# A change to a kernel

A Trainium2 kernel in raw Bass. Each change is traced through the code before it is run; then its result is given, and at the end why.

## The inputs

The reference program's inputs, by name, type and shape:

~~~text
x: float32 [64, 64, 256]
ctx_2048: float32 [64, 64, 256]
mask_1xSxS2_ff0: float32 [1, 64, 64]
L0_attn_W_in: float32 [256, 1288]
L0_attn_conv_w: float32 [768, 4]
L0_attn_conv_b: float32 [768]
L0_attn_dt_bias: float32 [8]
L0_attn_A_log: float32 [8]
L0_attn_D_param: float32 [8]
L0_attn_norm_w: float32 [512]
L0_attn_W_out: float32 [512, 256]
L0_xattn_Wq: float32 [256, 2048]
L0_xattn_bq: float32 [2048]
L0_xattn_Wk: float32 [256, 512]
L0_xattn_bk: float32 [512]
L0_xattn_Wv: float32 [256, 512]
L0_xattn_bv: float32 [512]
L0_xattn_Wo: float32 [2048, 256]
L0_xattn_qn_w: float32 [128]
L0_xattn_kn_w: float32 [128]
L0_ffn_w_gate: float32 [1024, 256]
L0_ffn_w_up: float32 [1024, 256]
L0_ffn_w_down: float32 [256, 1024]
L0_ffn_ln_weight: float32 [1024]
~~~

## The kernel

This version passes the check below. Parts that the changes do not touch are left out, as marked.

~~~python
from contextlib import ExitStack
import numpy as np
import concourse.bass as bass
from concourse import mybir
F32 = mybir.dt.float32
BF16 = mybir.dt.bfloat16
F32R = mybir.dt.float32r
ACT = mybir.ActivationFunctionType
ALU = mybir.AluOpType
AX = mybir.AxisListType
P = 128
SEQ = 64
D = 256
DC = D // P
PKW = 32
NG = P // PKW
DI = 512
NHM = 8
HP = DI // NHM
NCH = (DI + 2 * P) // P
XCH = DI // P
TAPS = 4
LN_EPS = 1e-5
NH, NKV, HD = 16, 4, 128
NPAIR = NH // 2
RMS_EPS = 1e-6
FF = 1024
FC = FF // P
QMAX = 127.0
QUANT_EPS = 1e-5
ROUND = 1.5 * 2.0 ** 23
ATANH = (0.33333320, 0.20003780, 0.14118310, 0.13425749)
LOG = 10
class Step:
    def __init__(self, sem, rate, k):
        self.sem, self.rate, self.k = sem, rate, k
def after(eng, step, tiles):
    if not isinstance(tiles, int) or tiles > 0:
        eng.wait_ge(step.sem, tiles * step.rate - (step.rate - step.k - 1))
def count(eng, step, value):
    if not isinstance(value, int) or value > 0:
        eng.wait_ge(step.sem, value)
def bcast(ap, shape):
    return ap.to_broadcast(shape)
def decoder_layer(nc, x, ctx_2048, mask, W_in, conv_w, conv_b, dt_bias, A_log, D_param, norm_w, W_out,
                  Wq, bq, Wk, bk, Wv, bv, Wo, qn_w, kn_w, w_gate, w_up, w_down, ln_weight, out):
    B = x.shape[0]
    TILES = B * SEQ // P
# ... lines 49 to 51 left out
    with ExitStack() as ctx:
        def sb(name, shape, dt=F32):
            return ctx.enter_context(nc.sbuf_tensor(name, shape, dt))
        def sem(name):
            return ctx.enter_context(nc.semaphore(name))
# ... lines 57 to 66 left out
        nw = sb("nw", [P, XCH])
        dtb = sb("dtb", [P, NHM])
        a_neg = sb("a_neg", [P, NHM])
        d_ch = sb("d_ch", [P, XCH])
        wq = sb("wq", [P, DC, NH * HD])
        wk_hi = sb("wk_hi", [P, DC, NKV * HD], F32R)
# ... lines 73 to 91 left out
        x1 = sb("x1", [P, D])
        m_st = sb("m_st", [P, 6])
        m_mv = sb("m_mv", [P, 4])
        m_xn = sb("m_xn", [P, D])
        m_xnT = sb("m_xnT", [P, DC, P])
        xc = sb("xc", [P, NCH, P])
        th = sb("th", [P, NCH, P])
        dts = sb("dts", [P, 12, NHM])
        later_r = sb("later_r", [P, P], F32R)
        dtA_hi = sb("dtA_hi", [P, NHM], F32R)
        dtA_lo = sb("dtA_lo", [P, NHM])
        seg_hi = sb("seg_hi", [P, NHM, SEQ], F32R)
        seg_lo = sb("seg_lo", [P, NHM, SEQ], F32R)
        decay = sb("decay", [P, NHM, SEQ])
        gm = sb("gm", [P, SEQ])
        mbd = sb("mbd", [P, NHM, P])
        xdt = sb("xdt", [P, NHM, HP])
        yT = sb("yT", [P, XCH, P])
        zs = sb("zs", [P, XCH, P])
        m_sq = sb("m_sq", [P, XCH, P])
        ssy = sb("ssy", [P, 3])
        c_in = sb("c_in", [P, D])
        x_x = sb("x_x", [P, D])
        x2 = sb("x2", [P, D])
        x_st = sb("x_st", [P, 6])
        x_mv = sb("x_mv", [P, 4])
        x_xn = sb("x_xn", [P, D])
        xcT = sb("xcT", [P, 2 * DC, P])
        c_hi = sb("c_hi", [P, DC, P], F32R)
        c_lo = sb("c_lo", [P, DC, P], F32R)
        kb = sb("kb", [P, NKV, HD])
# ... lines 123 to 148 left out
        h_sq = sb("h_sq", [P, FF])
        wv = h_sq[:].rearrange("p (c n) -> p c n", c=DC)
        w_stage = [qT[:].rearrange("p a h s -> p (a h s)"), q2[:].rearrange("p a h s -> p (a h s)"),
                   oT[:].rearrange("p h a s -> p (h a s)")]
        w_tern = [hl[:].bitcast(BF16), h[:].bitcast(BF16), hl[:].bitcast(BF16)]
        h_qb = sb("h_qb", [P, FF], BF16)
        h_qT = sb("h_qT", [P, FC, P], BF16)
        bank = [ctx.enter_context(nc.psum_tensor(f"bank{n}", [P, 512], F32)) for n in range(8)]
        M0, M1, M2, X0, X1, X2, F0, F1 = bank
        names = """p_waited v_waited g_waited sp_waited a_waited x_loaded c_loaded out_stored
          w_in_l w_conv w_skip w_out_l w_small w_q_l w_attn w_kv w_gate_l w_up_l w_down_l
          c_memset c_ident c_select c_later c_consts p_exp p_scaled p_wout p_qk p_hi p_lo
          q_sum q_tot q_step q_bf q_t q_evac
          xm_loaded m_stats+m_mean m_veps+m_rstd m_xn m_T m_xnT m_X2+m_Z+m_X1 m_tapb+m_tapa
          m_raw+m_rl+m_nabs m_u m_up+m_rec+m_ratio m_log m_dt+m_dtA m_dAh+m_dAl m_Rh+m_Rl m_seg m_E m_tz m_zs
          m_tap m_convb+m_conva m_tb+m_ta m_bc+m_xs m_G m_Gm+m_Ma m_Xtr m_Xdt
          m_Y m_y+m_yf m_sq m_ssy m_v4+m_ry m_out m_x1
          x_copy x_stats+x_mean x_veps+x_rstd x_xn x_T x_TT x_K+x_V x_kb+x_vb x_ksq x_kss x_kv+x_rk+x_kh
          x_chi+x_clo x_KT x_kT x_Q0+x_Q1+x_Q2+x_Q3 x_qb1 x_qb0+x_qb2+x_qb3 x_sq0+x_sq1+x_sq2+x_sq3 x_ss x_ssc x_ssT x_qv x_rq
          x_S0+x_S1 x_scaled0+x_scaled1 x_masked0+x_masked1 x_mx0+x_mx1 x_less0+x_less1 x_ex0+x_ex1
          x_sum0+x_inv0+x_sum1+x_inv1 x_p0+x_p1 x_PT0+x_PT1 x_pT0+x_pT1 x_O0+x_O1
          x_oT00+x_oT01+x_oT10+x_oT11 x_out x_x2
          f_copy f_stats+f_mean f_veps+f_rstd f_xn f_am+f_am2+f_r+f_s f_q1+f_q2 f_T f_qTc
          f_G0+f_U0+f_G1+f_U1 f_t0+f_t1 f_g0+f_h0+f_g1+f_h1 f_ss f_hl f_amh f_cs
          f_su+f_c+f_cc+f_css+f_var+f_rr+f_crr f_max+f_inv+f_dq+f_qs f_hq1+f_hq2 f_HT f_hT f_out f_x3""".split()
        s = {}
        for group in names:
            parts = group.split("+")
            shared = sem(group.replace("+", "_"))
            for k, part in enumerate(parts):
                s[part] = Step(shared, len(parts), k)
        x_Q = [s["x_Q0"], s["x_Q1"], s["x_Q2"], s["x_Q3"]]
        x_qb = [s["x_qb0"], s["x_qb1"], s["x_qb2"], s["x_qb3"]]
        x_q2 = [s["x_sq0"], s["x_sq1"], s["x_sq2"], s["x_sq3"]]
        x_S, x_s1, x_s2 = [s["x_S0"], s["x_S1"]], [s["x_scaled0"], s["x_scaled1"]], [s["x_masked0"], s["x_masked1"]]
        x_mx, x_s4, x_ex = [s["x_mx0"], s["x_mx1"]], [s["x_less0"], s["x_less1"]], [s["x_ex0"], s["x_ex1"]]
        x_sum, x_inv, x_p = [s["x_sum0"], s["x_sum1"]], [s["x_inv0"], s["x_inv1"]], [s["x_p0"], s["x_p1"]]
        x_PT, x_pT = [s["x_PT0"], s["x_PT1"]], [s["x_pT0"], s["x_pT1"]]
        x_O = [s["x_O0"], s["x_O1"]]
        x_oT = [[s["x_oT00"], s["x_oT01"]], [s["x_oT10"], s["x_oT11"]]]
        x_PTbank = [X1, F1]
        x_Obank = [[X2, X1], [X0, F1]]
        x_Qbank = [X0, X1, X2, X0]
        W_CONV, W_SKIP, W_SMALL, W_ATTN = 4, 3, 6, 3
        block = ctx.enter_context(nc.Block())
        def tiles(i):
            return [i + 2 - k if 0 <= i + 2 - k < TILES else None for k in range(7)]
        @block.sync
        def _(sp):
            def row(v, n):
                return v.rearrange("(o n) -> o n", o=1).to_broadcast([P, n])
            sp.dma_start(x_in[:], x_t[0]).then_inc(s["x_loaded"].sem, 16)
            sp.dma_start(w_in[:], W_in.rearrange("(c p) n -> p c n", p=P)).then_inc(s["w_in_l"].sem, 16)
            sp.dma_start(cw[:], conv_w.rearrange("(j p) w -> p j w", p=P)).then_inc(s["w_conv"].sem, 16)
            sp.dma_start(a_neg[:], row(A_log, NHM)).then_inc(s["w_conv"].sem, 16)
            sp.dma_start(dtb[:], row(dt_bias, NHM)).then_inc(s["w_conv"].sem, 16)
            sp.dma_start(cb[:], conv_b.rearrange("(j p) -> p j", p=P), allow_slow_non_contiguous=True).then_inc(s["w_conv"].sem, 16)
            for u in range(2):
                sp.dma_start(d_ch[u * HP:(u + 1) * HP, :],
                             D_param.rearrange("(j u) -> u j", u=2)[u:u + 1].to_broadcast([HP, XCH]),
                             allow_slow_non_contiguous=True).then_inc(s["w_skip"].sem, 16)
            sp.dma_start(nw[:], norm_w.rearrange("(j p) -> p j", p=P), allow_slow_non_contiguous=True).then_inc(s["w_skip"].sem, 16)
            sp.dma_start(w_out[:], W_out.rearrange("(j p) n -> p j n", p=P)).then_inc(s["w_out_l"].sem, 16)
            sp.dma_start(c_in[:], ctx_t[0]).then_inc(s["c_loaded"].sem, 16)
            def load_x(t):
                after(sp, s["m_xn"], t)
                sp.sem_inc(s["sp_waited"].sem, 1)
                count(sp, s["x_loaded"], t * 16)
                sp.sem_inc(s["sp_waited"].sem, 1)
                sp.dma_start(x_in[:], x_t[t]).then_inc(s["x_loaded"].sem, 16)
            def load_xm(t):
                after(sp, s["m_x1"], t)
                sp.sem_inc(s["sp_waited"].sem, 1)
                count(sp, s["xm_loaded"], t * 16)
                sp.sem_inc(s["sp_waited"].sem, 1)
                sp.dma_start(x_m[:], x_t[t]).then_inc(s["xm_loaded"].sem, 16)
            def load_ctx(t):
                after(sp, s["x_T"], t)
                sp.sem_inc(s["sp_waited"].sem, 1)
                count(sp, s["c_loaded"], t * 16)
                sp.sem_inc(s["sp_waited"].sem, 1)
                sp.dma_start(c_in[:], ctx_t[t]).then_inc(s["c_loaded"].sem, 16)
            def store(t):
                after(sp, s["f_x3"], t + 1)
                sp.sem_inc(s["sp_waited"].sem, 1)
                count(sp, s["out_stored"], t * 16)
                sp.sem_inc(s["sp_waited"].sem, 1)
                sp.dma_start(out_t[t], x3[:]).then_inc(s["out_stored"].sem, 16)
            def body(i):
                if not isinstance(i, int) or i + 2 < TILES:
                    load_x(i + 2)
                if not isinstance(i, int) or i < TILES:
                    load_xm(i)
                if not isinstance(i, int) or 0 < i < TILES:
                    load_ctx(i)
                if not isinstance(i, int) or i > 3:
                    store(i - 4)
# ... lines 246 to 249 left out
            sp.dma_start(wq[:], Wq.rearrange("(c p) n -> p c n", p=P)).then_inc(s["w_q_l"].sem, 16)
            sp.dma_start(bqT[:], bq.rearrange("(h p) -> p h", p=P), allow_slow_non_contiguous=True).then_inc(s["w_small"].sem, 16)
            sp.dma_start(qk_w[:, 0:1], qn_w.rearrange("(p o) -> p o", o=1)).then_inc(s["w_small"].sem, 16)
            sp.dma_start(qk_w[:, 1:2], kn_w.rearrange("(p o) -> p o", o=1)).then_inc(s["w_small"].sem, 16)
# ... lines 254 to 258 left out
            sp.dma_start(wo[:], Wo.rearrange("(h p) n -> p h n", p=P)).then_inc(s["w_attn"].sem, 16)
            for i in range(1, 5):
                body(i)
            with sp.Fori(5, TILES - 2) as i:
                body(i)
            for i in range(TILES - 2, TILES + 4):
                body(i)
            sp.wait_ge(s["out_stored"].sem, 16 * TILES)
        @block.gpsimd
        def _(pool):
            g = nc.gpsimd
            g.memset(ident[:], 0.0).then_inc(s["c_memset"].sem, 1)
            g.memset(ones[:], 1.0).then_inc(s["c_memset"].sem, 1)
            g.memset(minus_half[:], -0.5).then_inc(s["c_memset"].sem, 1)
            g.memset(pick[:], 0.0).then_inc(s["c_memset"].sem, 1)
            g.memset(mbd[:], 0.0).then_inc(s["c_memset"].sem, 1)
            pool.wait_ge(s["c_memset"].sem, 5)
            g.affine_select(out=ident[:], in_=ident[:], compare_op=ALU.not_equal, fill=1.0, base=0,
                            pattern=[[-1, P]], channel_multiplier=1).then_inc(s["c_ident"].sem, 1)
            g.affine_select(out=pick[:], in_=pick[:], compare_op=ALU.not_equal, fill=1.0, base=0,
                            pattern=[[1, 3], [-1, PKW]], channel_multiplier=0).then_inc(s["c_ident"].sem, 1)
            g.affine_select(out=later[:], in_=ones[:], compare_op=ALU.is_ge, fill=0.0,
                            base=-1, pattern=[[-1, P]], channel_multiplier=1).then_inc(s["c_select"].sem, 1)
            g.affine_select(out=upper[:], in_=ones[:], compare_op=ALU.is_ge, fill=0.0,
                            base=0, pattern=[[1, P]], channel_multiplier=-1).then_inc(s["c_select"].sem, 1)
            pool.wait_ge(s["c_ident"].sem, 2)
            g.tensor_copy(identb[:], ident[:]).then_inc(s["c_ident"].sem, 1)
            pool.wait_ge(s["c_ident"].sem, 3)
            pool.wait_ge(s["c_select"].sem, 5)
            g.memset(f_c[:], 0.0).then_inc(s["c_consts"].sem, 1)
            pool.wait_ge(s["w_conv"].sem, 16 * W_CONV)
            g.tensor_scalar(cw[:], cw[:], 0.5, None, ALU.mult).then_inc(s["p_scaled"].sem, 1)
# ... lines 291 to 293 left out
            def ready(step, tiles):
                after(pool, step, tiles)
                pool.sem_inc(s["g_waited"].sem, 1)
            def inv_sqrt(t, variance, veps, done, mv, eps):
                ready(variance, t + 1)
                g.tensor_scalar(mv[:, 2:3], mv[:, 1:2], eps, None, ALU.add).then_inc(veps.sem, 1)
                after(pool, veps, t + 1)
                g.tensor_tensor(mv[:, 3:4], mv[:, 2:3], minus_half[:, 0:1], ALU.pow).then_inc(done.sem, 1)
            def m_norm(t):
                inv_sqrt(t, s["m_mean"], s["m_veps"], s["m_rstd"], m_mv, LN_EPS)
            def m_dt_log(t):
                r, z = dts[:, 5, :], dts[:, 6, :]
                lo, hi, z2, r2 = dts[:, 7, :], dts[:, 10, :], dts[:, 3, :], dts[:, 4, :]
                ready(s["m_ratio"], t + 1)
                g.tensor_tensor(z, r, r, ALU.mult).then_inc(s["m_log"].sem, 1)
                count(pool, s["m_log"], t * LOG + 1)
                g.tensor_tensor(z2, z, z, ALU.mult).then_inc(s["m_log"].sem, 1)
                g.tensor_scalar(lo, z, ATANH[1], ATANH[0], ALU.mult, ALU.add).then_inc(s["m_log"].sem, 1)
                g.tensor_scalar(hi, z, ATANH[3], ATANH[2], ALU.mult, ALU.add).then_inc(s["m_log"].sem, 1)
                g.tensor_tensor(r2, r, r, ALU.add).then_inc(s["m_log"].sem, 1)
                count(pool, s["m_log"], t * LOG + 5)
                g.tensor_tensor(hi, hi, z2, ALU.mult).then_inc(s["m_log"].sem, 1)
                count(pool, s["m_log"], t * LOG + 6)
                g.tensor_tensor(lo, lo, hi, ALU.add).then_inc(s["m_log"].sem, 1)
                count(pool, s["m_log"], t * LOG + 7)
                g.tensor_tensor(lo, lo, z, ALU.mult).then_inc(s["m_log"].sem, 1)
                count(pool, s["m_log"], t * LOG + 8)
                g.tensor_tensor(lo, lo, r2, ALU.mult).then_inc(s["m_log"].sem, 1)
                count(pool, s["m_log"], t * LOG + 9)
                g.tensor_tensor(lo, lo, r2, ALU.add).then_inc(s["m_log"].sem, 1)
                count(pool, s["m_log"], t * LOG + 10)
                after(pool, s["m_rl"], t + 1)
                g.tensor_tensor(dts[:, 11, :], lo, dts[:, 8, :], ALU.add).then_inc(s["m_dt"].sem, 1)
                after(pool, s["m_dt"], t + 1)
                g.tensor_tensor(dts[:, 9, :], dts[:, 11, :], a_neg[:], ALU.mult).then_inc(s["m_dtA"].sem, 1)
                after(pool, s["m_Rl"], t)
                g.tensor_tensor(dtA_hi[:], dts[:, 11, :], a_neg[:], ALU.mult).then_inc(s["m_dAh"].sem, 1)
                after(pool, s["m_dtA"], t + 1)
                after(pool, s["m_dAh"], t + 1)
                g.tensor_tensor(dtA_lo[:], dts[:, 9, :], dtA_hi[:].bitcast(F32), ALU.subtract).then_inc(s["m_dAl"].sem, 1)
            def m_decay_in(t):
                after(pool, s["m_dAl"], t + 1)
                after(pool, s["m_seg"], t)
                g.tensor_tensor(seg_hi[:], bcast(causal[:, :].unsqueeze(1), [P, NHM, SEQ]),
                                bcast(dtA_hi[:].bitcast(F32).unsqueeze(2), [P, NHM, SEQ]), ALU.mult).then_inc(s["m_Rh"].sem, 1)
                g.tensor_tensor(seg_lo[:], bcast(causal[:, :].unsqueeze(1), [P, NHM, SEQ]),
                                bcast(dtA_lo[:].unsqueeze(2), [P, NHM, SEQ]), ALU.mult).then_inc(s["m_Rl"].sem, 1)
            def m_rms(t):
                ready(s["m_ssy"], t + 1)
                g.tensor_scalar(ssy[:, 1:2], ssy[:, 0:1], 1.0 / DI, 4.0 * LN_EPS, ALU.mult, ALU.add).then_inc(s["m_v4"].sem, 1)
                after(pool, s["m_v4"], t + 1)
                g.tensor_tensor(ssy[:, 2:3], ssy[:, 1:2], minus_half[:, 0:1], ALU.pow).then_inc(s["m_ry"].sem, 1)
            def x_norm(t):
                inv_sqrt(t, s["x_mean"], s["x_veps"], s["x_rstd"], x_mv, LN_EPS)
            def x_khat(t):
                ready(s["x_kss"], t + 1)
                g.tensor_scalar(kss[:, 1, :], kss[:, 0, :], 1.0 / HD, RMS_EPS, ALU.mult, ALU.add).then_inc(s["x_kv"].sem, 1)
                after(pool, s["x_kv"], t + 1)
                g.tensor_tensor(kss[:, 2, :], kss[:, 1, :], minus_half[:, 0:NKV], ALU.pow).then_inc(s["x_rk"].sem, 1)
                after(pool, s["x_rk"], t + 1)
                g.tensor_tensor(kb[:], kb[:], bcast(kss[:, 2, :].unsqueeze(2), [P, NKV, HD]),
                                ALU.mult).then_inc(s["x_kh"].sem, 1)
            def x_rms(t):
                after(pool, s["x_qv"], t + 1)
                g.tensor_tensor(rq[:, 1, :], rq[:, 0, :], minus_half[:, :], ALU.pow).then_inc(s["x_rq"].sem, 1)
            def x_split(t):
                after(pool, s["x_TT"], t + 1)
                ready(s["x_V"], t)
                g.tensor_copy(c_hi[:], xcT[:, DC:, :]).then_inc(s["x_chi"].sem, 1)
                after(pool, s["x_chi"], t + 1)
                g.tensor_tensor(c_lo[:], xcT[:, DC:, :], c_hi[:].bitcast(F32), ALU.subtract).then_inc(s["x_clo"].sem, 1)
            def x_mask(t, n):
                after(pool, x_s1[1], t + 1)
                g.tensor_tensor(pr_half[n], pr_half[n], bcast(mask2[:, :].unsqueeze(1), [P, NPAIR, SEQ]),
                                ALU.add).then_inc(x_s2[n].sem, 1)
            def x_sub(t, n):
                after(pool, x_mx[n], t + 1)
                g.tensor_tensor(pr_half[n], pr_half[n], bcast(mx[:, n, 0, :].unsqueeze(2), [P, NPAIR, SEQ]),
                                ALU.subtract).then_inc(x_s4[n].sem, 1)
            def x_prob(t, n):
                after(pool, x_inv[n], t + 1)
                g.tensor_tensor(pr_half[n], pr_half[n], bcast(mx[:, n, 2, :].unsqueeze(2), [P, NPAIR, SEQ]),
                                ALU.mult).then_inc(x_p[n].sem, 1)
            def f_norm(t):
                inv_sqrt(t, s["f_mean"], s["f_veps"], s["f_rstd"], f_mv, LN_EPS)
            def f_scales(t):
                ready(s["f_am2"], t + 1)
                g.tensor_scalar(f_sc[:, 5:6], f_c[:, 0:1], f_sc[:, 1:2], None, ALU.mult).then_inc(s["f_cs"].sem, 1)
                g.tensor_scalar(f_sc[:, 6:7], f_c[:, 1:2], f_sc[:, 1:2], None, ALU.mult).then_inc(s["f_su"].sem, 1)
                after(pool, s["f_cs"], t + 1)
                after(pool, s["f_su"], t + 1)
                g.tensor_tensor(f_sc[:, 7:8], f_sc[:, 5:6], f_sc[:, 6:7], ALU.mult).then_inc(s["f_c"].sem, 1)
# ... lines 386 to 397 left out
            def body(ms, mn, m, xa, xb, f, fb, first=None):
                if m is not None:
                    m_decay_in(m)
                if xa is not None:
                    x_norm(xa)
                if xb is not None:
                    x_mask(xb, 0)
                    x_mask(xb, 1)
                    x_sub(xb, 0)
                    x_sub(xb, 1)
                if f is not None:
                    f_norm(f)
                if xa is not None:
                    x_split(xa)
                if xb is not None:
                    x_prob(xb, 0)
                    x_prob(xb, 1)
                if first == 1:
                    pool.wait_ge(s["p_hi"].sem, 1)
                    g.tensor_tensor(wk_lo[:], wk, wk_hi[:].bitcast(F32), ALU.subtract).then_inc(s["p_lo"].sem, 1)
                    pool.wait_ge(s["p_hi"].sem, 2)
                    g.tensor_tensor(wv_lo[:], wv, wv_hi[:].bitcast(F32), ALU.subtract).then_inc(s["p_lo"].sem, 1)
                if f is not None:
                    f_scales(f)
                if ms is not None:
                    m_norm(ms)
                if m is not None:
                    m_rms(m)
                if xa is not None:
                    x_rms(xa)
                    x_khat(xa)
                if f is not None:
                    f_rms(f)
                if mn is not None:
                    m_dt_log(mn)
            m_norm(0)
            body(*tiles(-1))
            pool.wait_ge(s["w_out_l"].sem, 16)
            pool.wait_ge(s["w_skip"].sem, 16 * W_SKIP)
            g.tensor_tensor(w_out[:], w_out[:], bcast(nw[:, :].unsqueeze(2), [P, XCH, D]),
                            ALU.mult).then_inc(s["p_wout"].sem, 1)
            body(*tiles(0))
            pool.wait_ge(s["w_small"].sem, 16 * W_SMALL)
            g.tensor_tensor(qk_w[:, 2:3], qk_w[:, 0:1], qk_w[:, 1:2], ALU.mult).then_inc(s["p_qk"].sem, 1)
            pool.wait_ge(s["p_qk"].sem, 1)
            g.tensor_scalar(qk_w[:, 2:3], qk_w[:, 2:3], float(HD) ** -0.5, None, ALU.mult).then_inc(s["p_qk"].sem, 1)
            body(*tiles(1), first=1)
            pool.wait_ge(s["q_step"].sem, 9)
            g.tensor_scalar(f_c[:, 0:1], wmean[:, 0:1], 0.5 / QMAX, None, ALU.mult).then_inc(s["c_consts"].sem, 1)
            g.tensor_scalar(f_c[:, 1:2], wmean[:, 1:2], 1.0 / QMAX, None, ALU.mult).then_inc(s["c_consts"].sem, 1)
            g.tensor_scalar(f_c[:, 2:3], wmean[:, 2:3], 1.0 / QMAX, None, ALU.mult).then_inc(s["c_consts"].sem, 1)
            pool.wait_ge(s["c_consts"].sem, 4)
            for i in range(2, 5):
                body(*tiles(i))
# ... lines 452 to 456 left out
        def _(act):
# ... lines 458 to 461 left out
            def w_turned(n):
                for half in range(2):
                    act.wait_ge(s["q_t"].sem, 2 * n + half + 1)
                    w = (wgT, wuT, wdT)[n][:].rearrange("p a b -> p (a b)")
                    sc.copy(w[:, half * 1024:(half + 1) * 1024], (F0, F1)[half][:, :].bitcast(BF16)).then_inc(s["q_evac"].sem, 1)
            def x_keep(t):
                after(act, s["m_x1"], t + 1)
                after(act, s["x_x2"], t)
                sc.copy(x_x[:], x1[:]).then_inc(s["x_copy"].sem, 1)
            def f_keep(t):
                after(act, s["x_x2"], t + 1)
                after(act, s["f_x3"], t)
                sc.copy(x_f[:], x2[:]).then_inc(s["f_copy"].sem, 1)
            def m_xnT_copy(t):
                after(act, s["m_T"], t + 1)
                sc.copy(m_xnT[:], M0[:, 0:D].rearrange("p (c n) -> p c n", c=DC)).then_inc(s["m_xnT"].sem, 1)
            def m_dt_exp(t):
                after(act, s["m_nabs"], t + 1)
                sc.activation(dts[:, 2, :], dts[:, 1, :], ACT.Exp).then_inc(s["m_u"].sem, 1)
            def m_tap_bc(t):
                after(act, s["m_X2"], t + 1)
                after(act, s["m_raw"], t + 1)
                after(act, s["m_G"], t)
                for j in range(XCH, NCH):
                    last = sc.activation(xc[:, j, :], M0[:, (j - XCH) * P:(j - XCH + 1) * P], ACT.Identity,
                                         bias=cb[:, j:j + 1], scale=cw[:, j, TAPS - 1:TAPS])
                last.then_inc(s["m_tapb"].sem, 1)
# ... lines 489 to 495 left out
            def m_tanh_z(t):
                after(act, s["m_Z"], t + 1)
                after(act, s["m_yf"], t)
                sc.activation(zs[:], M1[:, :].rearrange("p (j n) -> p j n", j=XCH), ACT.Tanh, scale=0.5).then_inc(s["m_tz"].sem, 1)
            def m_tanh_bc(t):
                after(act, s["m_convb"], t + 1)
                sc.activation(th[:, XCH:NCH, :], xc[:, XCH:NCH, :], ACT.Tanh).then_inc(s["m_tb"].sem, 1)
            def m_tanh_x(t):
                after(act, s["m_conva"], t + 1)
                sc.activation(th[:, 0:XCH, :], xc[:, 0:XCH, :], ACT.Tanh).then_inc(s["m_ta"].sem, 1)
            def m_decay(t):
                after(act, s["m_seg"], t + 1)
                after(act, s["m_Ma"], t)
                sc.activation(decay[:], M1[:, :].rearrange("p (h l) -> p h l", h=NHM), ACT.Exp).then_inc(s["m_E"].sem, 1)
            def m_square(t):
                after(act, s["m_yf"], t + 1)
                after(act, s["m_ssy"], t)
                sc.activation(m_sq[:], yT[:], ACT.Square).then_inc(s["m_sq"].sem, 1)
            def x_T_copy(t):
                after(act, s["x_T"], t + 1)
                sc.copy(xcT[:], X2[:, :].rearrange("p (c n) -> p c n", c=2 * DC)).then_inc(s["x_TT"].sem, 1)
            def x_k_square(t):
                after(act, s["x_kb"], t + 1)
                sc.activation(ksq[:], kb[:], ACT.Square).then_inc(s["x_ksq"].sem, 1)
            def x_kT_copy(t):
                after(act, s["x_KT"], t + 1)
                sc.activation(kT[:], X2[:, :].rearrange("p (c n) -> p c n", c=NKV), ACT.Copy,
                              scale=qk_w[:, 2:3]).then_inc(s["x_kT"].sem, 1)
            def x_q_bias(t, g):
                after(act, x_Q[g], t + 1)
                for n in range(4):
                    last = sc.activation(qT[:, :, 4 * g + n, :], x_Qbank[g][:, n * P:(n + 1) * P].rearrange("p (a n) -> p a n", a=2),
                                         ACT.Identity, bias=bqT[:, 4 * g + n:4 * g + n + 1])
                last.then_inc(x_qb[g].sem, 1)
            def x_q_square(t, g):
                after(act, x_qb[g], t + 1)
                if g == 0:
                    after(act, s["x_ss"], t + 1)
                sc.activation(q2[:, :, 4 * g:4 * g + 4, :], qT[:, :, 4 * g:4 * g + 4, :], ACT.Square).then_inc(x_q2[g].sem, 1)
            def x_sums_copy(xa, m):
                after(act, s["x_ss"], (m if xa is None else xa + 1) + 1)
                sc.copy(ssr[:], M2[:, 0:2 * P]).then_inc(s["x_ssc"].sem, 1)
            def x_exp(t, n):
                after(act, x_s4[n], t + 1)
                sc.activation(pr_half[n], pr_half[n], ACT.Exp).then_inc(x_ex[n].sem, 1)
            def x_pT_copy(t, n):
                after(act, x_PT[n], t + 1)
                sc.copy(pT[:, 4 * n:4 * n + 4, :],
                        x_PTbank[n][:, :].rearrange("p (c n) -> p c n", c=4)).then_inc(x_pT[n].sem, 1)
            def x_o_copy(t, n, a):
                if (n, a) == (0, 0):
                    after(act, s["x_out"], t)
                after(act, x_O[n], t + 1)
                sc.copy(oT[:, 8 * n:8 * n + 8, a, :],
                        x_Obank[n][a][:, :].rearrange("p (h l) -> p h l", h=8)).then_inc(x_oT[n][a].sem, 1)
            def f_T_copy(t):
                after(act, s["f_T"], t + 1)
                sc.copy(f_qT[:], F0[:, 0:P].bitcast(BF16).rearrange("p (c n) -> p c n", c=DC)).then_inc(s["f_qTc"].sem, 1)
# ... lines 554 to 560 left out
            def f_square(t):
                after(act, s["f_h1"], t + 1)
                after(act, s["f_css"], t)
                sc.activation(h_sq[:], h[:], ACT.Square, accum_out=f_sc[:, 4:5]).then_inc(s["f_ss"].sem, 1)
            def f_hT_copy(t):
                after(act, s["f_HT"], t + 1)
                sc.copy(h_qT[:], F1[:, :].bitcast(BF16).rearrange("p (c n) -> p c n", c=FC)).then_inc(s["f_hT"].sem, 1)
# ... lines 568 to 653 left out
        def _(dve):
            v = nc.vector
            def statistics(t, src, st, mv, stats, mean):
                v.bn_stats(st[:], src).then_inc(stats.sem, 1)
                after(dve, stats, t + 1)
                dve.sem_inc(s["v_waited"].sem, 1)
                v.bn_aggr(mv[:, 0:2], st[:]).then_inc(mean.sem, 1)
            def normalise(t, src, mv, xn, rstd, done):
                after(dve, rstd, t + 1)
                v.tensor_scalar(xn[:], src, mv[:, 0:1], mv[:, 3:4], ALU.subtract, ALU.mult).then_inc(done.sem, 1)
            def m_spread(t):
                count(dve, s["x_loaded"], t * 16 + 16)
                v.bn_stats(m_st[:], x_in[:]).then_inc(s["m_stats"].sem, 1)
            def m_average(t):
                after(dve, s["m_stats"], t + 1)
                dve.sem_inc(s["v_waited"].sem, 1)
                v.bn_aggr(m_mv[:, 0:2], m_st[:]).then_inc(s["m_mean"].sem, 1)
            def m_norm(t):
                after(dve, s["m_T"], t)
                normalise(t, x_in[:], m_mv, m_xn, s["m_rstd"], s["m_xn"])
            def m_dt(t):
                after(dve, s["m_X2"], t + 1)
                v.tensor_tensor(dts[:, 0, :], M0[:, 2 * P:2 * P + NHM], dtb[:], ALU.add).then_inc(s["m_raw"].sem, 1)
                after(dve, s["m_raw"], t + 1)
                v.tensor_scalar(dts[:, 8, :], dts[:, 0, :], 0.0, None, ALU.max).then_inc(s["m_rl"].sem, 1)
# ... lines 679 to 687 left out
            def conv(t, bank, lo, hi, ready, done, base):
                after(dve, ready, t + 1)
                for back in range(1, TAPS):
                    if back > 1:
                        count(dve, s["m_tap"], t * 4 + base + back - 1)
                    for j in range(lo, hi):
                        o = xc[:, j, :].rearrange("p (a n) -> p a n", a=2)[:, :, back:]
                        src = bank[:, (j - lo) * P:(j - lo + 1) * P].rearrange("p (a n) -> p a n", a=2)[:, :, 0:SEQ - back]
                        last = v.scalar_tensor_tensor(out=o, in0=src, scalar=cw[:, j, TAPS - 1 - back:TAPS - back], in1=o,
                                                      op0=ALU.mult, op1=ALU.add)
                    last.then_inc((done if back == TAPS - 1 else s["m_tap"]).sem, 1)
            def m_conv_bc(t):
                conv(t, M0, XCH, NCH, s["m_tapb"], s["m_convb"], 0)
            def m_conv_x(t):
                conv(t, M2, 0, XCH, s["m_tapa"], s["m_conva"], 2)
            def m_silu_bc(t):
                after(dve, s["m_tb"], t + 1)
                v.scalar_tensor_tensor(out=xc[:, XCH:NCH, :], in0=th[:, XCH:NCH, :], scalar=1.0,
                                       in1=xc[:, XCH:NCH, :], op0=ALU.add, op1=ALU.mult).then_inc(s["m_bc"].sem, 1)
            def m_silu_x(t):
                after(dve, s["m_ta"], t + 1)
                v.scalar_tensor_tensor(out=xc[:, 0:XCH, :], in0=th[:, 0:XCH, :], scalar=1.0,
                                       in1=xc[:, 0:XCH, :], op0=ALU.add, op1=ALU.mult).then_inc(s["m_xs"].sem, 1)
            def m_silu_z(t):
                after(dve, s["m_tz"], t + 1)
                v.scalar_tensor_tensor(out=zs[:], in0=zs[:], scalar=1.0, in1=M1[:, :].rearrange("p (j n) -> p j n", j=XCH),
                                       op0=ALU.add, op1=ALU.mult).then_inc(s["m_zs"].sem, 1)
            def m_weights(t):
                after(dve, s["m_G"], t + 1)
                v.tensor_tensor(gm[:], M0[:, 320:320 + SEQ], causal[:], ALU.mult).then_inc(s["m_Gm"].sem, 1)
            def m_mix(t):
                after(dve, s["m_Gm"], t + 1)
                after(dve, s["m_E"], t + 1)
                v.tensor_tensor(mbd[0:SEQ, :, 0:SEQ], decay[0:SEQ, :, :],
                                bcast(gm[0:SEQ, :].unsqueeze(1), [SEQ, NHM, SEQ]), ALU.mult)
                v.tensor_tensor(mbd[SEQ:P, :, SEQ:P], decay[SEQ:P, :, :],
                                bcast(gm[SEQ:P, :].unsqueeze(1), [SEQ, NHM, SEQ]), ALU.mult).then_inc(s["m_Ma"].sem, 1)
            def m_xdt(t):
                after(dve, s["m_Xtr"], t + 1)
                after(dve, s["m_dt"], t + 1)
                v.tensor_tensor(xdt[:], M2[:, :].rearrange("p (h n) -> p h n", h=NHM), bcast(dts[:, 11, :].unsqueeze(2), [P, NHM, HP]),
                                ALU.mult).then_inc(s["m_Xdt"].sem, 1)
            def m_gate(t):
                after(dve, s["m_Y"], t + 1)
                after(dve, s["m_out"], t)
                after(dve, s["m_sq"], t)
                for j in range(XCH):
                    last = v.scalar_tensor_tensor(out=yT[:, j, :], in0=xc[:, j, :], scalar=d_ch[:, j:j + 1],
                                                  in1=M0[:, j * P:(j + 1) * P], op0=ALU.mult, op1=ALU.add)
                last.then_inc(s["m_y"].sem, 1)
                after(dve, s["m_y"], t + 1)
                v.tensor_tensor(yT[:], yT[:], zs[:], ALU.mult).then_inc(s["m_yf"].sem, 1)
            def m_total(t):
                after(dve, s["x_ssT"], t + 1)
                v.tensor_reduce(ssy[:, 0:1], M2[:, 2 * P:3 * P].rearrange("p (g r) -> p g r", g=NG)[:, :, 2],
                                AX.X, ALU.add).then_inc(s["m_ssy"].sem, 1)
            def m_residual(t):
                after(dve, s["m_out"], t + 1)
                after(dve, s["m_ry"], t + 1)
                count(dve, s["xm_loaded"], t * 16 + 16)
                after(dve, s["x_copy"], t)
                v.scalar_tensor_tensor(out=x1[:], in0=M2[:, 0:D], scalar=ssy[:, 2:3], in1=x_m[:],
                                       op0=ALU.mult, op1=ALU.add).then_inc(s["m_x1"].sem, 1)
            def x_stats(t):
                after(dve, s["m_x1"], t + 1)
                statistics(t, x1[:], x_st, x_mv, s["x_stats"], s["x_mean"])
            def x_norm(t):
                normalise(t, x1[:], x_mv, x_xn, s["x_rstd"], s["x_xn"])
            def x_kv(t):
                after(dve, s["x_K"], t + 1)
                v.tensor_tensor(kb[:].rearrange("p a b -> p (a b)"), X2[:, :], bk_r[:], ALU.add).then_inc(s["x_kb"].sem, 1)
            def x_vb_add(t):
                after(dve, s["x_V"], t + 1)
                v.tensor_tensor(vb[:], X0[:, :], bv_r[:], ALU.add).then_inc(s["x_vb"].sem, 1)
            def x_k_sum(t):
                after(dve, s["x_ksq"], t + 1)
                v.tensor_reduce(kss[:, 0, :], ksq[:], AX.X, ALU.add).then_inc(s["x_kss"].sem, 1)
            def x_q_bias(t, g):
                after(dve, x_Q[g], t + 1)
                v.tensor_tensor(qT[:, :, 4 * g:4 * g + 4, :].rearrange("p a h n -> p h a n"),
                                x_Qbank[g][:, :].rearrange("p (h a n) -> p h a n", h=4, a=2),
                                bcast(bqT[:, 4 * g:4 * g + 4].unsqueeze(2).unsqueeze(3), [P, 4, 2, SEQ]),
                                ALU.add).then_inc(x_qb[g].sem, 1)
            def x_q_mean(t):
                after(dve, s["x_ssT"], t + 2)
                v.tensor_scalar(rq[:, 0, :].rearrange("p (a r g) -> p a r g", a=2, r=2),
                                M2[:, 2 * P:4 * P].rearrange("p (a g r) -> p a r g", a=2, g=NG)[:, :, 0:2, :],
                                1.0 / HD, RMS_EPS, ALU.mult, ALU.add).then_inc(s["x_qv"].sem, 1)
            def x_scale(t, a):
                after(dve, x_S[a], t + 1)
                after(dve, s["x_rq"], t + 1)
                v.tensor_tensor(pr[:, :, a, :], (X0, X1)[a][:, :].rearrange("p (j e) -> p j e", j=NPAIR),
                                bcast(rq[:, 1, a * NPAIR:(a + 1) * NPAIR].unsqueeze(2), [P, NPAIR, SEQ]),
                                ALU.mult).then_inc(x_s1[a].sem, 1)
            def x_max(t, n):
                after(dve, x_s2[n], t + 1)
                v.tensor_reduce(mx[:, n, 0, :], pr_half[n], AX.X, ALU.max).then_inc(x_mx[n].sem, 1)
            def x_total(t, n):
                after(dve, x_ex[n], t + 1)
                v.tensor_reduce(mx[:, n, 1, :], pr_half[n], AX.X, ALU.add).then_inc(x_sum[n].sem, 1)
                after(dve, x_sum[n], t + 1)
                v.reciprocal(mx[:, n, 2, :], mx[:, n, 1, :]).then_inc(x_inv[n].sem, 1)
            def x_residual(t):
                after(dve, s["x_out"], t + 1)
                after(dve, s["x_copy"], t + 1)
                after(dve, s["f_copy"], t)
                v.tensor_tensor(x2[:], X1[:, 0:D], x_x[:], ALU.add).then_inc(s["x_x2"].sem, 1)
            def f_stats(t):
                after(dve, s["x_x2"], t + 1)
                statistics(t, x2[:], f_st, f_mv, s["f_stats"], s["f_mean"])
            def f_norm(t):
                normalise(t, x2[:], f_mv, f_xn, s["f_rstd"], s["f_xn"])
            def f_range(t):
                after(dve, s["f_xn"], t + 1)
                v.tensor_reduce(f_sc[:, 0:1], f_xn[:], AX.X, ALU.max, apply_absolute_value=True).then_inc(s["f_am"].sem, 1)
                after(dve, s["f_am"], t + 1)
                v.tensor_scalar(f_sc[:, 1:2], f_sc[:, 0:1], QUANT_EPS, None, ALU.max).then_inc(s["f_am2"].sem, 1)
# ... lines 805 to 808 left out
            def f_quant(t):
                after(dve, s["f_s"], t + 1)
                v.tensor_scalar(f_xn[:], f_xn[:], f_sc[:, 3:4], ROUND, ALU.mult, ALU.add).then_inc(s["f_q1"].sem, 1)
                after(dve, s["f_q1"], t + 1)
                v.tensor_scalar(f_qb[:], f_xn[:], ROUND, None, ALU.subtract).then_inc(s["f_q2"].sem, 1)
# ... lines 814 to 821 left out
            def f_weight(t):
                after(dve, s["f_h1"], t + 1)
                v.tensor_tensor(hl[:], h[:], lnw[:], ALU.mult).then_inc(s["f_hl"].sem, 1)
            def f_hquant(t):
                after(dve, s["f_hl"], t + 1)
                v.tensor_reduce(f_sc[:, 13:14], hl[:], AX.X, ALU.max, apply_absolute_value=True).then_inc(s["f_amh"].sem, 1)
                after(dve, s["f_amh"], t + 1)
                after(dve, s["f_crr"], t + 1)
# ... lines 830 to 848 left out
            def w_sum(n):
                dve.wait_ge((s["w_gate_l"], s["w_up_l"], s["w_down_l"])[n].sem, 16)
                v.tensor_reduce(wsum[:, n:n + 1], w_stage[n], AX.X, ALU.add, apply_absolute_value=True).then_inc(s["q_sum"].sem, 1)
            def w_scale(n):
                dve.wait_ge(s["q_tot"].sem, n + 1)
# ... lines 854 to 964 left out
            body(*tiles(-1), first=-1)
            dve.wait_ge(s["w_skip"].sem, 16 * W_SKIP)
            body(*tiles(0), first=0)
            dve.wait_ge(s["w_small"].sem, 16 * W_SMALL)
# ... lines 969 to 978 left out
        def _(pe):
            mm = nc.tensor.matmul
            def split_product(out, left, right, first, last):
                mm(out, left[0], right[0], start=first, stop=False)
                mm(out, left[0], right[1], start=False, stop=False)
                return mm(out, left[1], right[0], start=False, stop=last)
            def m_transpose(t):
                after(pe, s["m_xn"], t + 1)
                after(pe, s["m_Gm"], t)
                for c in range(DC):
                    last = nc.tensor.transpose(M0[:, c * P:(c + 1) * P], m_xn[:, c * P:(c + 1) * P], ident[:])
                last.then_inc(s["m_T"].sem, 1)
            def m_project_bc(t):
                after(pe, s["m_xnT"], t + 1)
                after(pe, s["m_y"], t)
                for j in range(XCH, NCH):
                    for c in range(DC):
                        mm(M0[:, (j - XCH) * P:(j - XCH + 1) * P], w_in[:, c, DI + j * P:DI + (j + 1) * P],
                           m_xnT[:, c, :], start=(c == 0), stop=(c == DC - 1))
                for c in range(DC):
                    last = mm(M0[:, 2 * P:2 * P + NHM], m_xnT[:, c, :], w_in[:, c, DI + NCH * P:],
                              start=(c == 0), stop=(c == DC - 1))
                last.then_inc(s["m_X2"].sem, 1)
            def m_project_x(t):
                after(pe, s["m_x1"], t)
                for j in range(XCH):
                    for c in range(DC):
                        last = mm(M2[:, j * P:(j + 1) * P], w_in[:, c, DI + j * P:DI + (j + 1) * P],
                                  m_xnT[:, c, :], start=(c == 0), stop=(c == DC - 1))
                last.then_inc(s["m_X1"].sem, 1)
            def m_project_z(t):
                after(pe, s["m_E"], t)
                after(pe, s["m_xnT"], t + 1)
                for j in range(XCH):
                    for c in range(DC):
                        last = mm(M1[:, j * P:(j + 1) * P], w_in[:, c, j * P:(j + 1) * P], m_xnT[:, c, :],
                                  start=(c == 0), stop=(c == DC - 1))
                last.then_inc(s["m_Z"].sem, 1)
            def m_segments(t):
                after(pe, s["m_Rl"], t + 1)
                after(pe, s["m_zs"], t + 1)
                mm(M1[:, :], later_r[:], seg_hi[:].rearrange("p h l -> p (h l)"), start=True, stop=False)
                mm(M1[:, :], later_r[:], seg_lo[:].rearrange("p h l -> p (h l)"), start=False, stop=True).then_inc(s["m_seg"].sem, 1)
            def m_scores(t):
                after(pe, s["m_bc"], t + 1)
                for a in range(2):
                    half = slice(a * SEQ, (a + 1) * SEQ)
                    last = mm(M0[half, 320:320 + SEQ], xc[:, XCH, half], xc[:, XCH + 1, half], start=True, stop=True)
                last.then_inc(s["m_G"].sem, 1)
            def m_x_turn(t):
                after(pe, s["m_xs"], t + 1)
                for j in range(XCH):
                    last = nc.tensor.transpose(M2[:, j * P:(j + 1) * P], xc[:, j, :], ident[:])
                last.then_inc(s["m_Xtr"].sem, 1)
            def m_mix(t, mn):
                if mn is not None:
                    after(pe, s["m_xnT"], mn + 1)
                after(pe, s["m_Ma"], t + 1)
                after(pe, s["m_Xdt"], t + 1)
                for n in range(NHM):
                    last = mm(M0[(n % 2) * HP:(n % 2 + 1) * HP, (n // 2) * P:(n // 2 + 1) * P], xdt[:, n, :], mbd[:, n, :],
                              start=True, stop=True)
                last.then_inc(s["m_Y"].sem, 1)
            def m_output(t, xa):
                if xa is not None:
                    after(pe, s["x_qv"], xa + 1)
                after(pe, s["m_ssy"], t + 1)
                after(pe, s["m_yf"], t + 1)
                for j in range(XCH):
                    last = mm(M2[:, 0:D], yT[:, j, :], w_out[:, j, :], start=(j == 0), stop=(j == XCH - 1))
                last.then_inc(s["m_out"].sem, 1)
            def x_transpose(t):
                after(pe, s["x_xn"], t + 1)
                count(pe, s["c_loaded"], t * 16 + 16)
                after(pe, s["x_kT"], t)
                for c in range(DC):
                    nc.tensor.transpose(X2[:, c * P:(c + 1) * P], x_xn[:, c * P:(c + 1) * P], ident[:])
# ... lines 1056 to 1058 left out
            def x_queries(t, g):
                if g == 0:
                    after(pe, s["x_scaled0"], t)
                    after(pe, s["x_TT"], t + 1)
                elif g == 1:
                    after(pe, s["x_scaled1"], t)
                elif g == 3:
                    after(pe, x_qb[0], t + 1)
                for n in range(4 * g, 4 * g + 4):
                    for c in range(DC):
                        last = mm(x_Qbank[g][:, (n % 4) * P:(n % 4 + 1) * P], wq[:, c, n * HD:(n + 1) * HD],
                                  xcT[:, c, :], start=(c == 0), stop=(c == DC - 1))
                last.then_inc(x_Q[g].sem, 1)
            def x_sums(xa, m):
                if m is not None:
                    after(pe, s["m_Xdt"], m + 1)
                if xa is not None:
                    after(pe, x_q2[3], xa + 1)
                    for r in range(2):
                        for g in range(NG):
                            j = r * NG + g
                            last = mm(M2[g * PKW:(g + 1) * PKW, 0:2 * P], pick[:, r, :],
                                      q2[:, :, 2 * j:2 * j + 2, :].rearrange("p a h s -> p a (h s)"),
                                      start=(r == 0), stop=(r == 1 and m is None))
                if m is not None:
                    after(pe, s["m_sq"], m + 1)
                    for g in range(NG):
                        last = mm(M2[g * PKW:(g + 1) * PKW, 0:P], pick[:, 2, :], m_sq[:, g, :], start=xa is None, stop=True)
                last.then_inc(s["x_ss"].sem, 1)
            def x_sums_turn(xa, m):
                after(pe, s["x_ssc"], (m if xa is None else xa + 1) + 1)
                pe.sem_inc(s["p_waited"].sem, 1)
                for a in range(2 if xa is not None else 1):
                    last = nc.tensor.transpose(M2[:, 2 * P + a * P:2 * P + (a + 1) * P],
                                               ssr[:, a * P:(a + 1) * P], ident[:])
                last.then_inc(s["x_ssT"].sem, 1)
# ... lines 1095 to 1107 left out
            def x_k_turn(t):
                after(pe, s["x_kh"], t + 1)
                for n in range(NKV):
                    last = nc.tensor.transpose(X2[:, n * P:(n + 1) * P], kb[:, n, :], ident[:])
                last.then_inc(s["x_KT"].sem, 1)
            def x_scores(t, a):
# ... lines 1114 to 1118 left out
                for j in range(NPAIR):
                    for u in range(2):
                        last = mm((X0, X1)[a][u * SEQ:(u + 1) * SEQ, j * SEQ:(j + 1) * SEQ], qT[:, a, 2 * j + u, :],
                                  kT[:, j // 2, a * SEQ:(a + 1) * SEQ], start=True, stop=True)
                last.then_inc(x_S[a].sem, 1)
            def x_p_turn(t, n, xa):
# ... lines 1125 to 1170 left out
            def f_h_turn(t):
                after(pe, s["f_hq2"], t + 1)
                for j in range(FC):
                    last = nc.tensor.transpose(F1[:, j * 64:(j + 1) * 64].bitcast(BF16), h_qb[:, j * P:(j + 1) * P], identb[:])
                last.then_inc(s["f_HT"].sem, 1)
# ... lines 1176 to 1181 left out
            def w_total(n):
                pe.wait_ge(s["q_sum"].sem, n + 1)
                if n == 2:
                    pe.wait_ge(s["q_evac"].sem, 2)
                mm(F0[:, n:n + 1], ones[:], wsum[:, n:n + 1], start=True, stop=True).then_inc(s["q_tot"].sem, 1)
            def w_turn(n):
                pe.wait_ge(s["q_bf"].sem, n + 1)
# ... lines 1189 to 1290 left out
_INS = ['x', 'ctx_2048', 'mask_1xSxS2_ff0', 'L0_attn_W_in', 'L0_attn_conv_w', 'L0_attn_conv_b', 'L0_attn_dt_bias',
# ... lines 1292 to 1294 left out
def kernel(**inputs):
# ... lines 1296 to 1299 left out
    for name in _INS:
        a = np.ascontiguousarray(inputs[name])
        arrays[f"in_{name}"] = a
        args.append(nc.dram_tensor(f"in_{name}", a.shape, mybir.dt.from_np(a.dtype), kind="ExternalInput").ap())
    shape = inputs["x"].shape
    args.append(nc.dram_tensor("out", shape, F32, kind="ExternalOutput").ap())
# ... lines 1306 to 1309 left out
~~~

## The check

Each version is built for the chip and then run in the instruction-level simulator with its race detector on. The run must end, and the outputs must be finite and agree with the reference within bounds. A version can fail by a data race, a semaphore race, a deadlock, NaN or inf, wrong values, a read of memory that it has not written, or a refusal by the build. The simulator fills memory that was never written with NaN and refuses most reads of bytes that still belong to an earlier tile.

## Change 1, to the kernel above

~~~diff
--- before.py
+++ after.py
@@ -104,7 +104,8 @@
         seg_lo = sb("seg_lo", [P, NHM, SEQ], F32R)
         decay = sb("decay", [P, NHM, SEQ])
         gm = sb("gm", [P, SEQ])
-        mbd = sb("mbd", [P, NHM, P])
+        mw = sb("mw", [P, NHM, SEQ])
+        xd = sb("xd", [P, XCH, P])
         xdt = sb("xdt", [P, NHM, HP])
         yT = sb("yT", [P, XCH, P])
         zs = sb("zs", [P, XCH, P])
@@ -161,7 +162,7 @@
           q_sum q_tot q_step q_bf q_t q_evac
           xm_loaded m_stats+m_mean m_veps+m_rstd m_xn m_T m_xnT m_X2+m_Z+m_X1 m_tapb+m_tapa
           m_raw+m_rl+m_nabs m_u m_up+m_rec+m_ratio m_log m_dt+m_dtA m_dAh+m_dAl m_Rh+m_Rl m_seg m_E m_tz m_zs
-          m_tap m_convb+m_conva m_tb+m_ta m_bc+m_xs m_G m_Gm+m_Ma m_Xtr m_Xdt
+          m_tap m_convb+m_conva m_tb+m_ta m_bc+m_xs m_G m_Gm+m_Ma m_Xtr m_Xdt m_xd
           m_Y m_y+m_yf m_sq m_ssy m_v4+m_ry m_out m_x1
           x_copy x_stats+x_mean x_veps+x_rstd x_xn x_T x_TT x_K+x_V x_kb+x_vb x_ksq x_kss x_kv+x_rk+x_kh
           x_chi+x_clo x_KT x_kT x_Q0+x_Q1+x_Q2+x_Q3 x_qb1 x_qb0+x_qb2+x_qb3 x_sq0+x_sq1+x_sq2+x_sq3 x_ss x_ssc x_ssT x_qv x_rq
@@ -189,6 +190,7 @@
         x_PTbank = [X1, F1]
         x_Obank = [[X2, X1], [X0, F1]]
         x_Qbank = [X0, X1, X2, X0]
+        m_mixed = [M0[:, 0:2 * P], M2[:, 2 * P:4 * P]]
         W_CONV, W_SKIP, W_SMALL, W_ATTN = 4, 3, 6, 3
         block = ctx.enter_context(nc.Block())
         def tiles(i):
@@ -271,8 +273,7 @@
             g.memset(ones[:], 1.0).then_inc(s["c_memset"].sem, 1)
             g.memset(minus_half[:], -0.5).then_inc(s["c_memset"].sem, 1)
             g.memset(pick[:], 0.0).then_inc(s["c_memset"].sem, 1)
-            g.memset(mbd[:], 0.0).then_inc(s["c_memset"].sem, 1)
-            pool.wait_ge(s["c_memset"].sem, 5)
+            pool.wait_ge(s["c_memset"].sem, 4)
             g.affine_select(out=ident[:], in_=ident[:], compare_op=ALU.not_equal, fill=1.0, base=0,
                             pattern=[[-1, P]], channel_multiplier=1).then_inc(s["c_ident"].sem, 1)
             g.affine_select(out=pick[:], in_=pick[:], compare_op=ALU.not_equal, fill=1.0, base=0,
@@ -338,6 +339,11 @@
                                 bcast(dtA_hi[:].bitcast(F32).unsqueeze(2), [P, NHM, SEQ]), ALU.mult).then_inc(s["m_Rh"].sem, 1)
                 g.tensor_tensor(seg_lo[:], bcast(causal[:, :].unsqueeze(1), [P, NHM, SEQ]),
                                 bcast(dtA_lo[:].unsqueeze(2), [P, NHM, SEQ]), ALU.mult).then_inc(s["m_Rl"].sem, 1)
+            def m_skip(t):
+                after(pool, s["m_xs"], t + 1)
+                after(pool, s["m_y"], t)
+                g.tensor_tensor(xd[:], xc[:, 0:XCH, :], bcast(d_ch[:, :].unsqueeze(2), [P, XCH, P]),
+                                ALU.mult).then_inc(s["m_xd"].sem, 1)
             def m_rms(t):
                 ready(s["m_ssy"], t + 1)
                 g.tensor_scalar(ssy[:, 1:2], ssy[:, 0:1], 1.0 / DI, 4.0 * LN_EPS, ALU.mult, ALU.add).then_inc(s["m_v4"].sem, 1)
@@ -417,6 +423,8 @@
                     g.tensor_tensor(wk_lo[:], wk, wk_hi[:].bitcast(F32), ALU.subtract).then_inc(s["p_lo"].sem, 1)
                     pool.wait_ge(s["p_hi"].sem, 2)
                     g.tensor_tensor(wv_lo[:], wv, wv_hi[:].bitcast(F32), ALU.subtract).then_inc(s["p_lo"].sem, 1)
+                if m is not None:
+                    m_skip(m)
                 if f is not None:
                     f_scales(f)
                 if ms is not None:
@@ -432,8 +440,8 @@
                     m_dt_log(mn)
             m_norm(0)
             body(*tiles(-1))
+            pool.wait_ge(s["w_skip"].sem, 16 * W_SKIP)
             pool.wait_ge(s["w_out_l"].sem, 16)
-            pool.wait_ge(s["w_skip"].sem, 16 * W_SKIP)
             g.tensor_tensor(w_out[:], w_out[:], bcast(nw[:, :].unsqueeze(2), [P, XCH, D]),
                             ALU.mult).then_inc(s["p_wout"].sem, 1)
             body(*tiles(0))
@@ -718,10 +726,8 @@
             def m_mix(t):
                 after(dve, s["m_Gm"], t + 1)
                 after(dve, s["m_E"], t + 1)
-                v.tensor_tensor(mbd[0:SEQ, :, 0:SEQ], decay[0:SEQ, :, :],
-                                bcast(gm[0:SEQ, :].unsqueeze(1), [SEQ, NHM, SEQ]), ALU.mult)
-                v.tensor_tensor(mbd[SEQ:P, :, SEQ:P], decay[SEQ:P, :, :],
-                                bcast(gm[SEQ:P, :].unsqueeze(1), [SEQ, NHM, SEQ]), ALU.mult).then_inc(s["m_Ma"].sem, 1)
+                after(dve, s["m_Y"], t)
+                v.tensor_tensor(mw[:], decay[:], bcast(gm[:, :].unsqueeze(1), [P, NHM, SEQ]), ALU.mult).then_inc(s["m_Ma"].sem, 1)
             def m_xdt(t):
                 after(dve, s["m_Xtr"], t + 1)
                 after(dve, s["m_dt"], t + 1)
@@ -731,9 +737,10 @@
                 after(dve, s["m_Y"], t + 1)
                 after(dve, s["m_out"], t)
                 after(dve, s["m_sq"], t)
-                for j in range(XCH):
-                    last = v.scalar_tensor_tensor(out=yT[:, j, :], in0=xc[:, j, :], scalar=d_ch[:, j:j + 1],
-                                                  in1=M0[:, j * P:(j + 1) * P], op0=ALU.mult, op1=ALU.add)
+                after(dve, s["m_xd"], t + 1)
+                for a in range(2):
+                    tokens = slice(a * SEQ, (a + 1) * SEQ)
+                    last = v.tensor_tensor(yT[:, :, tokens], m_mixed[a].rearrange("p (j l) -> p j l", j=XCH), xd[:, :, tokens], ALU.add)
                 last.then_inc(s["m_y"].sem, 1)
                 after(dve, s["m_y"], t + 1)
                 v.tensor_tensor(yT[:], yT[:], zs[:], ALU.mult).then_inc(s["m_yf"].sem, 1)
@@ -1035,9 +1042,13 @@
                     after(pe, s["m_xnT"], mn + 1)
                 after(pe, s["m_Ma"], t + 1)
                 after(pe, s["m_Xdt"], t + 1)
-                for n in range(NHM):
-                    last = mm(M0[(n % 2) * HP:(n % 2 + 1) * HP, (n // 2) * P:(n // 2 + 1) * P], xdt[:, n, :], mbd[:, n, :],
-                              start=True, stop=True)
+                pe.sem_inc(s["p_waited"].sem, 1)
+                for j in range(XCH):
+                    for a in range(2):
+                        rows = slice(a * SEQ, (a + 1) * SEQ)
+                        for u in range(2):
+                            last = mm(m_mixed[a][u * HP:(u + 1) * HP, j * SEQ:(j + 1) * SEQ], xdt[rows, 2 * j + u, :],
+                                      mw[rows, 2 * j + u, :], start=True, stop=True)
                 last.then_inc(s["m_Y"].sem, 1)
             def m_output(t, xa):
                 if xa is not None:
@@ -1071,7 +1082,7 @@
                 last.then_inc(x_Q[g].sem, 1)
             def x_sums(xa, m):
                 if m is not None:
-                    after(pe, s["m_Xdt"], m + 1)
+                    after(pe, s["m_y"], m + 1)
                 if xa is not None:
                     after(pe, x_q2[3], xa + 1)
                     for r in range(2):
~~~

### Trace

1. The hunks, in order.
   - `mbd` [P,8,128] goes; `mw` [P,8,64] and `xd` [P,4,128] come.
   - Semaphore `m_xd` is added at rate 1.
   - `m_mixed` = M0 columns 0:256 and M2 columns 256:512.
   - The `mbd` memset goes; the `c_memset` wait drops from 5 to 4.
   - Pool gains `m_skip`, called after `x_prob` and the `first == 1` part, before `f_scales`.
   - The waits on `w_skip` and `w_out_l` swap.
   - DVE `m_mix` becomes one product into `mw`, with a wait on `m_Y`.
   - DVE `m_gate` waits on `m_xd` and does two adds, one from M0 and one from M2.
   - PE `m_mix` becomes 16 matmuls with K=64, plus a `p_waited` increment.
   - PE `x_sums` waits on `m_y` instead of `m_Xdt`.

2. Space and constants. `mbd` took 8·128·4 = 4096 bytes per partition; `mw` takes 2048 and `xd` 2048, so the total is unchanged. Four `c_memset` increments remain (ident, ones, minus_half, pick), matching `pool.wait_ge(s["c_memset"].sem, 4)`. No printed wait elsewhere uses `c_memset`.

3. Was the memset needed? `mbd` held zeros off the diagonal blocks. `mw` is written in full by `v.tensor_tensor(mw[:], decay[:], ...)` before `m_Ma`, and PE waits `after(pe, s["m_Ma"], t + 1)`. No unwritten byte of `mw` is read.

4. Arithmetic of the mix. Old output for n=2j+u at columns j·128+token was `xdt[:, n, :]` transposed times a block-diagonal matrix. New, for a=1, j=3, u=1: rows 64:128, head 7, output M2 partitions 64:128, columns 256+192 to 256+256, taking K=64, M=64, N=64. Only tokens of the same half contributed before, so the sum is the same. `gm` in rows 64:128 comes from `M0[half, 320:384]` of that half, so the pairing holds. For j=0, a=0, u=0 the output is M0[0:64, 0:64].

5. Arithmetic of the gate. `m_mixed[a]` rearranged with j=4 gives l=64, and `yT[:, :, tokens]` and `xd[:, :, tokens]` are both [128,4,64]. `xd` is `xc` times `d_ch[p, j]`, whose rows u·64.. hold D[2j+u], as the old scalar did. `xc` is read after `m_xs`, which marks the finished silu. One PSUM input and one SBUF input is within the Trainium skill's limit of one PSUM tensor input for VectorE. GpSimd's `m_skip` touches only SBUF.

6. Do the two row tiles meet in one bank? The Trainium skill's PSUM page says different row tiles may not access one bank together, while column tiles on disjoint partitions may. Rows 0:64 always write M0 and rows 64:128 always write M2; u changes only the column tile. Within the function each bank has one row tile, and `start=True, stop=True` leaves no group open across its neighbours' clears.

7. M0 hazards. `m_transpose(t+1)` may write M0 after `m_Gm` of t; `m_mix` waits `after(pe, s["m_xnT"], mn + 1)`, so ACT has read it. `m_project_bc` of the next tile waits `after(pe, s["m_y"], t)`, so the gate's reads are done. The `gm` columns were read before `m_Gm`, and `m_Ma` follows that.

8. M2 hazards, before. The last M2 writer is `m_x_turn`; its reader `m_xdt` increments `m_Xdt`, which PE waits for. The older columns 256:512 from `x_sums_turn` were read by `x_q_mean` and `m_total`; `m_output` waits for `x_qv` and `m_ssy`, then `m_x1` lets `m_project_x` start. So nothing old is still being read.

9. M2 hazards, after. Can `x_sums` write the bank while DVE reads columns 256:512? It now starts with `after(pe, s["m_y"], m + 1)`: for m=0 that is 1·2−1 = 1, the count given after the second add. The old `m_Xdt` wait follows through `m_Y`. `x_sums_turn` and `m_output` come later by `x_ssc` and `m_ssy`. The bank is free.

10. Does that wait close a cycle on PE? `x_sums` already contained `after(pe, s["m_sq"], m + 1)`, and `m_sq` follows `m_yf`, which follows `m_y`. So `m_mix` already had to precede `x_sums` on PE. Moving the wait ahead of the `pick` matmuls holds back no increment but `x_ss`, which comes at the end either way.

11. Reuse of the new buffers. `mw`: `after(dve, s["m_Y"], t)` puts the previous tile's 16 matmuls first; the Trainium skill says matmuls complete in program order, so the increment on the last covers all. `xd`: `after(pool, s["m_y"], t)` waits for 2t−1; t=1 gives 1, after both adds of tile 0; t=5 gives 9. Read side: `after(dve, s["m_xd"], t + 1)`.

12. Reuse of `xc` columns 0:4 now that Pool reads them. The next writer, `m_tap_x`, is left out. It must take M2's projection, and `m_project_x` waits `after(pe, s["m_x1"], t)`; back from `m_x1` run `m_out`, `m_yf`, `m_y`, `m_xd`. Any consumer of the finished `m_X1` is therefore behind Pool's read.

13. Is `d_ch` loaded before Pool's first read? `tiles(-1)` gives m = None, so the first `m_skip` is in `body(*tiles(0))`, after `pool.wait_ge(s["w_skip"].sem, 16 * W_SKIP)`. The swap with `w_out_l` still leaves both waits before the `w_out` product.

14. Semaphore counts. `m_xs` is k=1 of rate 2: m_skip(0) waits for 2, m_skip(3) for 8; both increments come from DVE in queue order. `m_xd` has a single incrementer. `p_waited` is waited on by no printed line.

15. Can Pool and DVE deadlock? `m_skip` sits behind `x_sub`, `f_norm`, `x_split` and `x_prob`, which need DVE's `x_max`, `f_stats`, `x_total`; in body 1 also behind `p_hi`. `m_gate` now waits for `m_skip`. If DVE ran `m_gate` of tile m before `x_total` of xb, the two would block each other. The DVE body order and the `p_hi` writer are left out, so this stays unproved. The printed lines give no dependence of xb's softmax on `m_y` of m: it uses `x_rq` of an older tile. Behind `m_skip`, `f_scales` and `m_rms` wait longer, but `m_xs` needs only taps, conv and tanh on the printed lines.

16. Forecast. No printed line yields a fault. The riskiest new access is DVE's read of M2 columns 256:512 against `x_sums`, closed by `after(pe, s["m_y"], m + 1)`. The remaining danger is a cycle between Pool's late `m_skip` and DVE's `m_gate`, in the unseen order. The version is expected to pass.

Verdict before the run: it passes the check (chance of passing: 78 in 100).

### Result

The version passed the check. It also gave the right result on a Trainium2 chip.

## Why change 1 passed

A near version failed with a data race:

~~~text
PsumBankConflict: PSUM bank conflict (core 0): DVE READ(bank2) and the earlier PE WRITE(bank2) both use PSUM bank 2, partitions 0-31, and nothing orders them: the earlier instruction is PE instruction #173 and engine DVE is only synchronized with PE instructions through #162.
Prior Instruction I-3700 :  PE Matmult out=[dt.float32@bank2_set:[[512, 32], [1, 256]]] in=[dt.float32@q2_set+512:[[2048, 128], [1024, 2], [1, 128]], dt.float32@pick_set+32:[[96, 128], [1, 32]]] start_tensor_calc=False stop_tensor_calc=False tile_size=(128, 32) tile_position=(0, 0) 
[cut]
~~~

From that version to this one:

~~~diff
--- before.py
+++ after.py
@@ -441,6 +441,6 @@
             m_norm(0)
             body(*tiles(-1))
+            pool.wait_ge(s["w_skip"].sem, 16 * W_SKIP)
             pool.wait_ge(s["w_out_l"].sem, 16)
-            pool.wait_ge(s["w_skip"].sem, 16 * W_SKIP)
             g.tensor_tensor(w_out[:], w_out[:], bcast(nw[:, :].unsqueeze(2), [P, XCH, D]),
                             ALU.mult).then_inc(s["p_wout"].sem, 1)
@@ -1083,5 +1083,5 @@
             def x_sums(xa, m):
                 if m is not None:
-                    after(pe, s["m_Xdt"], m + 1)
+                    after(pe, s["m_y"], m + 1)
                 if xa is not None:
                     after(pe, x_q2[3], xa + 1)
~~~

The riskiest place is bank M2 between `m_mix` and `x_sums`. The second-half tokens now land in `M2[:, 2 * P:4 * P]`, so DVE's `m_gate` reads M2 after `m_Y`. Before the change `m_gate` read only M0; the last DVE read of M2 ahead of `x_sums` was `m_xdt`, so `after(pe, s["m_Xdt"], m + 1)` was enough.

The near version kept that old wait. Its message names a PE write to bank 2 with `pick_set+32` and `q2_set+512`. That is the `pick[:, r, :]` matmul of `x_sums` with r=1, g=0 (j=4, heads from 8, 8·64 = 512). It writes columns 0 to 255 on partitions 0-31. The DVE read of bank 2 is likely the second add of `m_gate`, on columns 256 to 511. DVE was synchronized with PE only through #162, while this write is #173.

Different columns do not help: the Trainium skill's PSUM page counts a collision per bank and 32-partition quadrant, and the message does too. `after(pe, s["m_y"], m + 1)` puts every `pick` matmul behind both adds. The older `after(pe, s["m_sq"], m + 1)` could not, because it stands after the `q2` matmuls.

The trace in hindsight. The forecast was right. Step 9 decided it: it asked whether `x_sums` could write the bank while DVE reads columns 256:512 and closed that with the `m_y` wait, count 1 for m=0, which recounts correctly. Step 10 noted that `m_sq` follows `m_y` without saying that `m_sq` alone would leave the `q2` matmuls exposed; the near run shows it.

Step 12 rested partly on the left-out `m_tap_x`, and step 15 on the left-out DVE `body` order and `p_hi` writer. The pass settles step 15's doubt for the simulated run: Pool's late `m_skip` and `m_gate` did not deadlock. The chip's right result is a separate run that agrees.

To carry over. To carry over: when a matmul's output moves into part of another PSUM bank, make the wait of the next TensorE writer of that bank in the same 32-partition quadrants cover the new last reader as well as the old one, even if the columns are disjoint, and check that the wait stands before the first write.
